# Transformer block with Gaussian token embedding, attention and routed mixture of experts

A Trainium2 kernel in raw Bass, and a series of changes to it. Each change is traced through the code, then its result is given.

The kernel embeds tokens through Gaussian centers, runs latent attention, routes tokens and applies a mixture of 64 experts, one phase per function. In `experts`, four sweeps of 1024 tokens each run 128 steps, one per expert and half-sweep of 512 tokens. The sync engine loads weights into a ring of four, GPSIMD splits them into `w_hi` and `w_lo`, the tensor engine fills `ps_h`, the scalar engine applies `Gelu` and the vector engine scales by the routing weight in `ps_c`. A second set of matmuls accumulates in `ps_y`; the result is turned back into `ps_c`, added to `h` into `y`, and stored. Within `experts`, counting semaphores order the handoffs between engines, and loop-carried waits are computed from the sweep and step indices.

## The inputs

The reference program's inputs, by name, type and shape:

~~~text
x: int32 [16, 256]
fside_BS_position: float32 [16, 256]
L0_tok_embeddings: float32 [3072, 128]
L0_tok_centers: float32 [3072]
L0_tok_log_variances: float32 [3072]
L0_attn_W_DQ: float32 [128, 64]
L0_attn_W_UQ: float32 [64, 256]
L0_attn_W_QR: float32 [64, 256]
L0_attn_W_DKV: float32 [128, 128]
L0_attn_W_UK: float32 [128, 64]
L0_attn_W_UV: float32 [128, 128]
L0_attn_W_KR: float32 [128, 64]
L0_attn_W_VR: float32 [128, 512]
L0_attn_W_O: float32 [512, 128]
L0_attn_q_ln_w: float32 [64]
L0_attn_kv_ln_w: float32 [128]
L0_attn_q_head_norm_w: float32 [64]
L0_attn_k_head_norm_w: float32 [64]
L0_ffn_w1: float32 [64, 128, 256]
L0_ffn_b1: float32 [64, 256]
L0_ffn_w2: float32 [64, 256, 128]
L0_ffn_b2: float32 [64, 128]
L0_ffn_router_w: float32 [128, 64]
L0_ffn_router_b: float32 [64]
~~~

## The kernel

This version passes the check below. Parts that the changes do not touch are left out, as marked.

~~~python
from contextlib import ExitStack
import numpy as np
import concourse.bass as bass
from concourse import mybir
F32 = mybir.dt.float32
F32R = mybir.dt.float32r
I32 = mybir.dt.int32
ACT = mybir.ActivationFunctionType
ALU = mybir.AluOpType
AX = mybir.AxisListType
P = 128
BATCH, SEQ, DIM = 16, 256, 128
TOKENS = BATCH * SEQ
TILES = TOKENS // P
CENTERS = 3072
CHUNKS = CENTERS // P
TOPK = 10
CHR_JUMP = 2.0
HEADS, KV, HD, DN, DR = 8, 2, 64, 32, 32
GROUP = HEADS // KV
LQ, LKV = 64, 128
EXPERTS, HIDDEN, ACTIVE = 64, 256, 42
DROPPED = EXPERTS - ACTIVE
RMS_EPS = 1e-6
LN_EPS = 1e-5
MARK = -3.0e38
MASKED = -1.0e30
GT = 512
SWEEP_TOKENS = 2 * GT
SWEEPS = TOKENS // SWEEP_TOKENS
WRING = 4
C_Q, C_KV, C_KR, C_COLS = 0, LQ, LQ + LKV, LQ + LKV + KV * DR + DIM
C_RES = C_COLS - DIM
NH = HEADS + KV
def after(eng, sem, value):
    if not isinstance(value, int) or value > 0:
        eng.wait_ge(sem, value)
def hold(eng, sem, value):
    eng.wait_ge(sem, value)
    if not isinstance(value, int):
        eng.nop(nofuse=True)
# ... lines 42 to 54 left out
def lm_tower(nc, tok, pos, emb, centers, logvar, w_dq, w_uq, w_qr, w_dkv, w_uk, w_uv, w_kr, w_vr, w_o,
             q_ln, kv_ln, q_hn, k_hn, w1, b1, w2, b2_rev, router_rev, router_b_rev, rope_cos, rope_sin, out):
    with ExitStack() as whole:
        def keep(name, shape, dt=F32):
            return whole.enter_context(nc.sbuf_tensor(name, shape, dt))
# ... lines 60 to 78 left out
        with ExitStack() as mid:
            qk = mid.enter_context(nc.sbuf_tensor("qk", [P, TILES, HEADS + KV, HD], F32))
            v_all = mid.enter_context(nc.sbuf_tensor("v_all", [P, TILES, KV * HD], F32))
            ss = mid.enter_context(nc.sbuf_tensor("ss", [P, TILES, 2], F32))
            hs = mid.enter_context(nc.sbuf_tensor("hs", [P, TILES, HEADS + KV], F32))
            with ExitStack() as first:
                c_raw = first.enter_context(nc.sbuf_tensor("c_raw", [P, TILES, C_COLS], F32))
# ... lines 86 to 88 left out
        with ExitStack() as last:
            x_hi = last.enter_context(nc.sbuf_tensor("x_hi", [P, TOKENS], F32R))
            x_lo = last.enter_context(nc.sbuf_tensor("x_lo", [P, TOKENS], F32R))
            comb_t = last.enter_context(nc.sbuf_tensor("comb_t", [P, TOKENS], F32R))
            route(nc, h, ident, ones_row, router_rev, router_b_rev, mv, rstd, x_hi, x_lo, comb_t)
            experts(nc, h, ident, pair_ident, x_hi, x_lo, comb_t, w1, b1, w2, b2_rev, out)
def setup(nc, tok, pos, w_dq, w_uq, w_qr, w_dkv, w_uk, w_uv, w_kr, w_vr, w_o, q_ln, kv_ln, q_hn, k_hn,
          rope_cos, rope_sin, ident, pair_ident, ones_row, causal, npos, w_latent, w_q, w_kv, w_out, k_scale,
          cos2, sin2):
    with ExitStack() as ctx:
        def sb(name, shape, dt=F32):
            return ctx.enter_context(nc.sbuf_tensor(name, shape, dt))
        def sem(name):
            return ctx.enter_context(nc.semaphore(name))
# ... lines 103 to 113 left out
        ps_pos = ctx.enter_context(nc.psum_tensor("ps_pos", [P, 512], F32))
        ps_vr = ctx.enter_context(nc.psum_tensor("ps_vr", [P, GROUP, P], F32))
        ps_m = ctx.enter_context(nc.psum_tensor("ps_m", [P, 512], F32))
# ... lines 117 to 163 left out
        def _(pool):
            pool.memset(ident[:], 0.0).then_inc(zeroed, 1)
            pool.memset(pair_ident[:], 0.0).then_inc(zeroed, 1)
            pool.memset(causal[:], 0.0).then_inc(zeroed, 1)
            pool.memset(ones_row[:], 1.0).then_inc(zeroed, 1)
            pool.wait_ge(zeroed, 4)
            pool.affine_select(out=ident[:], in_=ident[:], compare_op=ALU.not_equal, fill=1.0, base=0,
                               pattern=[[-1, P]], channel_multiplier=1).then_inc(masks, 1)
            pool.affine_select(out=causal[:], in_=causal[:], compare_op=ALU.is_ge, fill=MASKED, base=0,
                               pattern=[[-1, P]], channel_multiplier=1).then_inc(masks, 1)
            pool.affine_select(out=pair_ident[:], in_=pair_ident[:], compare_op=ALU.not_equal, fill=1.0, base=0,
                               pattern=[[-1, EXPERTS]], channel_multiplier=1).then_inc(masks, 1)
            pool.wait_ge(masks, 3)
            pool.affine_select(out=pair_ident[:], in_=pair_ident[:], compare_op=ALU.not_equal, fill=1.0,
                               base=-EXPERTS, pattern=[[-1, EXPERTS]], channel_multiplier=1).then_inc(masks, 1)
        @block.vector
        def _(dve):
            dve.wait_ge(rows_in, 32)
            dve.tensor_copy(tok_f[:], tok_rows[:]).then_inc(posf, 1)
            dve.wait_ge(posf, 1)
            dve.scalar_tensor_tensor(out=abs_rows[:], in0=tok_f[:], scalar=CHR_JUMP, in1=pos_rows[:],
                                     op0=ALU.mult, op1=ALU.add).then_inc(abs_ready, 1)
            dve.wait_ge(pos_t, 1)
            dve.tensor_scalar(npos[:], ps_pos[:, 0:TILES], -1.0, None, ALU.mult)
            dve.wait_ge(loads, 16 * n_loads)
            dve.tensor_scalar(w_q[:], wq_in[:], qln[:, 0:1], None, ALU.mult)
            dve.tensor_scalar(w_kv[:], wkv_in[:], kvln[:, 0:1], None, ALU.mult)
            dve.scalar_tensor_tensor(out=k_scale[:], in0=hn[:, 0:1], scalar=float(HD) ** -0.5, in1=hn[:, 1:2],
                                     op0=ALU.mult, op1=ALU.mult)
            dve.wait_ge(vr_turned, 1)
            dve.tensor_copy(vr_t[:], ps_vr[:]).then_inc(vr_copied, 1)
            dve.wait_ge(m_ready, 1)
            dve.tensor_copy(w_latent[:, LQ + LKV + KV * DR:], ps_m[:, 0:DIM])
        @block.tensor
        def _(pe):
            pe.wait_ge(masks, 4)
            pe.wait_ge(abs_ready, 1)
            pe.transpose(ps_pos[:, 0:TILES], abs_rows[:], ident[0:TILES, 0:TILES]).then_inc(pos_t, 1)
            pe.wait_ge(out_in, 16 * 2 * KV)
            for j in range(GROUP):
                last = pe.transpose(ps_vr[:, j, :], vr_in[:, j].rearrange("k g d -> k (g d)"), ident[:])
            last.then_inc(vr_turned, 1)
            pe.wait_ge(vr_copied, 1)
            for j in range(GROUP):
                last = pe.matmul(ps_m[:, 0:DIM], vr_t[:, j, :], w_out[:, j, :], start=(j == 0), stop=(j == GROUP - 1))
            last.then_inc(m_ready, 1)
def embed(nc, emb, centers, logvar, h, ident, npos, mv):
    PARTS = 2
    PC = CHUNKS // PARTS
    with ExitStack() as ctx:
        def sb(name, shape, dt=F32):
            return ctx.enter_context(nc.sbuf_tensor(name, shape, dt))
        def sem(name):
            return ctx.enter_context(nc.semaphore(name))
# ... lines 218 to 230 left out
        ps_t = [ctx.enter_context(nc.psum_tensor(f"ps_t{k}", [P, PC, P], F32)) for k in range(PARTS)]
        ps_h = ctx.enter_context(nc.psum_tensor("ps_h", [P, 2, 512], F32))
# ... lines 233 to 249 left out
        def _(sp):
            sp.dma_start(cent[:], centers.rearrange("(a n) -> a n", a=1).broadcast_to([P, CENTERS])).then_inc(loads, 16)
            sp.dma_start(neg_prec[:], logvar.rearrange("(a n) -> a n", a=1).broadcast_to([P, CENTERS])
                         ).then_inc(loads, 16)
            sp.dma_start(table[:], emb.rearrange("(c p) d -> p c d", p=P)).then_inc(table_in, 16)
        @block.scalar
        def _(act):
            act.wait_ge(loads, 32)
            act.activation(neg_prec[:], neg_prec[:], ACT.Exp, scale=-1.0).then_inc(prec_exp, 1)
            def copy_out(t):
                for k in range(PARTS):
                    act.wait_ge(turned, t * PARTS + (k + 1))
                    after(act, product, t)
                    act.activation(gauss_t[:, k], ps_t[k][:], ACT.Copy).then_inc(copied, 1)
            def step(t, b):
                after(act, z_read, t - 1)
                act.activation(z[:, b % 2, :], cent[:], ACT.Square, bias=npos[:, bass.ds(t, 1)]).then_inc(squared, 1)
                if not isinstance(t, int) or t >= 2:
                    copy_out(t - 2)
                act.wait_ge(z_ready, t + 1)
                act.activation(gauss[:, b % 2, :], z[:, b % 2, :], ACT.Exp).then_inc(gauss_ready, 1)
            in_pairs(act, step, TILES)
            copy_out(TILES - 2)
            copy_out(TILES - 1)
        @block.gpsimd
        def _(pool):
            pool.wait_ge(prec, 1)
            def step(t, b):
                pool.wait_ge(squared, t + 1)
                pool.tensor_tensor(z[:, b % 2, :], z[:, b % 2, :], neg_prec[:], ALU.mult).then_inc(z_ready, 1)
            in_pairs(pool, step, TILES)
# ... lines 281 to 312 left out
        def _(pe):
            pe.wait_ge(table_in, 16)
            def step(t, b):
                pe.wait_ge(chosen, t + 1)
                for k in range(PARTS):
                    after(pe, copied, (t - 1) * PARTS + (k + 1))
                    for c in range(PC):
                        at = (k * PC + c) * P
                        last = pe.transpose(ps_t[k][:, c, :], gauss[:, b, at:at + P], ident[:])
                    last.then_inc(turned, 1)
                after(pe, tile_done, t - 1)
                for k in range(PARTS):
                    pe.wait_ge(copied, t * PARTS + (k + 1))
                    for c in range(PC):
                        last = pe.matmul(ps_h[:, b, 0:DIM], gauss_t[:, k, c, :], table[:, k * PC + c, :],
                                         start=(k == 0 and c == 0), stop=(k == PARTS - 1 and c == PC - 1))
                last.then_inc(product, 1)
            in_pairs(pe, step, TILES)
def project(nc, h, ident, w_latent, mv, rstd, c_raw, ss):
    with ExitStack() as ctx:
        def sb(name, shape, dt=F32):
            return ctx.enter_context(nc.sbuf_tensor(name, shape, dt))
        def sem(name):
            return ctx.enter_context(nc.semaphore(name))
# ... lines 337 to 341 left out
        ps_x = ctx.enter_context(nc.psum_tensor("ps_x", [P, 2, 512], F32))
        ps_c = ctx.enter_context(nc.psum_tensor("ps_c", [P, 2, 512], F32))
# ... lines 344 to 354 left out
        def _(act):
            act.wait_ge(var_eps, 1)
            act.activation(root[:], shifted[:], ACT.Sqrt).then_inc(rooted, 1)
            def latents(t, b):
                act.wait_ge(projected, t + 1)
                act.activation(c_raw[:, t, :], ps_c[:, b, 0:C_COLS], ACT.Copy).then_inc(c_copied, 1)
                act.wait_ge(c_copied, t + 1)
                after(act, squared, t)
                act.activation(junk[:, C_Q:C_KV], c_raw[:, t, C_Q:C_KV], ACT.Square, accum_out=ss[:, t, 0:1])
                act.activation(junk[:, C_KV:C_KR], c_raw[:, t, C_KV:C_KR], ACT.Square, accum_out=ss[:, t, 1:2]
                               ).then_inc(squared, 1)
            def step(t, b):
                act.wait_ge(turned, t + 1)
                act.activation(x_t[:, b, :], ps_x[:, b, 0:P], ACT.Copy).then_inc(x_copied, 1)
                if not isinstance(t, int) or t >= 1:
                    latents(t - 1, 1 - b)
            in_pairs(act, step, TILES)
            latents(TILES - 1, 1)
        @block.vector
        def _(dve):
            dve.tensor_scalar(shifted[:], mv[:, :, 1], LN_EPS, None, ALU.add).then_inc(var_eps, 1)
            dve.wait_ge(rooted, 1)
            dve.reciprocal(rstd[:], root[:]).then_inc(rstd_ready, 1)
            dve.wait_ge(rstd_ready, 1)
            def add_residual(t):
                dve.wait_ge(c_copied, t + 1)
                dve.tensor_tensor(h[:, t, :], h[:, t, :], c_raw[:, t, C_RES:C_COLS], ALU.add)
            def step(t, b):
                after(dve, turned, t - 1)
                dve.tensor_scalar(xn[:, b, :], h[:, t, :], mv[:, t, 0:1], rstd[:, bass.ds(t, 1)], ALU.subtract,
                                  ALU.mult).then_inc(normed, 1)
                if not isinstance(t, int) or t >= 2:
                    add_residual(t - 2)
            in_pairs(dve, step, TILES)
            add_residual(TILES - 2)
            add_residual(TILES - 1)
        @block.tensor
        def _(pe):
            def product(t, b):
                pe.wait_ge(x_copied, t + 1)
                after(pe, c_copied, t - 1)
                pe.matmul(ps_c[:, b, 0:C_COLS], x_t[:, b, :], w_latent[:], start=True, stop=True
                          ).then_inc(projected, 1)
            def step(t, b):
                pe.wait_ge(normed, t + 1)
                after(pe, x_copied, t - 1)
                pe.transpose(ps_x[:, b, 0:P], xn[:, b, :], ident[:]).then_inc(turned, 1)
                if not isinstance(t, int) or t >= 1:
                    product(t - 1, 1 - b)
            in_pairs(pe, step, TILES)
            product(TILES - 1, 1)
def heads(nc, ident, w_q, w_kv, cos2, sin2, c_raw, ss, qk, v_all, hs):
    with ExitStack() as ctx:
        def sb(name, shape, dt=F32):
            return ctx.enter_context(nc.sbuf_tensor(name, shape, dt))
        def sem(name):
            return ctx.enter_context(nc.semaphore(name))
# ... lines 412 to 419 left out
        ps_ct = ctx.enter_context(nc.psum_tensor("ps_ct", [P, 2, 512], F32))
        ps_q = ctx.enter_context(nc.psum_tensor("ps_q", [P, 2, 512], F32))
        ps_kv = ctx.enter_context(nc.psum_tensor("ps_kv", [P, 2, 512], F32))
# ... lines 423 to 503 left out
def attend(nc, h, ident, causal, w_out, k_scale, qk, v_all, hs, mv):
    UNITS = 2 * BATCH
    with ExitStack() as ctx:
        def sb(name, shape, dt=F32):
            return ctx.enter_context(nc.sbuf_tensor(name, shape, dt))
        def sem(name):
            return ctx.enter_context(nc.semaphore(name))
# ... lines 511 to 524 left out
        ps_s = ctx.enter_context(nc.psum_tensor("ps_s", [P, HEADS, SEQ], F32))
        ps_p = ctx.enter_context(nc.psum_tensor("ps_p", [P, HEADS, P], F32))
        ps_qy = ctx.enter_context(nc.psum_tensor("ps_qy", [P, GROUP, P], F32))
        ps_ko = ctx.enter_context(nc.psum_tensor("ps_ko", [P, GROUP, P], F32))
# ... lines 529 to 544 left out
        y_ready = sem("y_ready")
        y_added = sem("y_added")
        mv_step = sem("mv_step")
        block = ctx.enter_context(nc.Block(name="attend"))
        def blocks_before(u, r):
            whole = u // 2 if isinstance(u, int) else (u - r % 2) // 2
            return whole * 3 + r % 2
# ... lines 552 to 561 left out
            def copy_o(u):
                act.wait_ge(mixed, u + 1)
                act.activation(o_t[:], ps_ko[:], ACT.Copy).then_inc(o_copied, 1)
# ... lines 565 to 602 left out
        def _(dve):
# ... lines 604 to 606 left out
            def copy_p(u, r, block_count, k):
                dve.wait_ge(p_turned, block_count + 1)
                dve.tensor_copy(p_t[:, k], ps_p[:]).then_inc(p_copied, 1)
            def invert(u, r):
                dve.wait_ge(exp_done, u + 1)
                dve.reciprocal(rinv[:, r, :], rowsum[:, r, :]).then_inc(rinv_ready, 1)
# ... lines 613 to 622 left out
            def add_y(u):
                link = chained(dve, mv_step, u * 2)
                dve.wait_ge(y_ready, u + 1)
                dve.tensor_tensor(h[:, u, :], h[:, u, :], ps_qy[:, 0, :], ALU.add).then_inc(y_added, 1)
                hold(dve, y_added, u + 1)
                link(dve.bn_stats(stats[:], h[:, u, :]))
                link(dve.bn_aggr(mvt[:], stats[:]))
# ... lines 630 to 650 left out
        def _(pe):
# ... lines 652 to 658 left out
            def turn_qk(u, r):
                q = r % 2
                pe.wait_ge(qk_normed, u + 1)
                after(pe, y_added, u - 2)
                after(pe, o_copied, u - 2)
                for j in range(GROUP):
# ... lines 665 to 707 left out
            for u in (UNITS - 2, UNITS - 1):
# ... lines 709 to 711 left out
                mix(u, u % 4, blocks_before(u, u))
                after(pe, y_added, u)
                project_out(u)
def route(nc, h, ident, ones_row, router_rev, router_b_rev, mv, rstd, x_hi, x_lo, comb_t):
    with ExitStack() as ctx:
        def sb(name, shape, dt=F32):
            return ctx.enter_context(nc.sbuf_tensor(name, shape, dt))
        def sem(name):
            return ctx.enter_context(nc.semaphore(name))
# ... lines 721 to 727 left out
        e1 = sb("e1", [P, 2, EXPERTS])
        s1 = sb("s1", [P, 2, 1])
        r1 = sb("r1", [P, 2, 1])
        neg_r1 = sb("neg_r1", [P, 2, 1])
        neg_p = sb("neg_p", [P, 2, EXPERTS])
        left = sb("left", [P, EXPERTS])
        low = sb("low", [P, 8])
        e2 = sb("e2", [P, 2, EXPERTS])
        top = sb("top", [P, EXPERTS])
        s2 = sb("s2", [P, 1])
        r2 = sb("r2", [P, 1])
        c_hi = sb("c_hi", [P, EXPERTS], F32R)
        c_pair = sb("c_pair", [P, 2, 2 * EXPERTS])
        ps_x = ctx.enter_context(nc.psum_tensor("r_ps_x", [P, 2, 512], F32))
        ps_l = ctx.enter_context(nc.psum_tensor("ps_l", [P, 2, 512], F32))
        ps_c = ctx.enter_context(nc.psum_tensor("r_ps_c", [P, 2, 512], F32))
        loads = sem("r_loads")
        var_eps = sem("r_var_eps")
        rooted = sem("r_rooted")
        rstd_ready = sem("r_rstd_ready")
        normed = sem("r_normed")
        turned = sem("r_turned")
        x_copied = sem("r_x_copied")
        hi_ready = sem("hi_ready")
        x_used = sem("x_used")
        logits = sem("logits")
        max_ready = sem("r_max_ready")
        exp_one = sem("exp_one")
        probs = sem("probs")
        exp_two = sem("exp_two")
        top_step = sem("top_step")
        pair_ready = sem("pair_ready")
        pair_turned = sem("pair_turned")
        pair_copied = sem("pair_copied")
        block = ctx.enter_context(nc.Block(name="route"))
        def cols(t):
            return bass.ds(t * P, P)
        @block.sync
        def _(sp):
            sp.dma_start(rw[:], router_rev).then_inc(loads, 16)
            sp.dma_start(rb[:], router_b_rev.rearrange("(a n) -> a n", a=1)).then_inc(loads, 16)
        @block.scalar
        def _(act):
            act.wait_ge(var_eps, 1)
            act.activation(root[:], shifted[:], ACT.Sqrt).then_inc(rooted, 1)
            def copy_x(t, b):
                act.wait_ge(turned, t + 1)
                after(act, x_used, t - 1)
                act.activation(x_s[:, b, :], ps_x[:, b, 0:P], ACT.Copy).then_inc(x_copied, 1)
                act.activation(x_hi[:, cols(t)], ps_x[:, b, 0:P], ACT.Copy).then_inc(hi_ready, 1)
            def first_exp(t, b):
                act.wait_ge(max_ready, t + 1)
                act.activation(e1[:, b, :], ps_l[:, b, 0:EXPERTS], ACT.Exp, bias=neg_max[:, b, :],
                               accum_out=s1[:, b, :]).then_inc(exp_one, 1)
            def second_exp(t, b):
                act.wait_ge(probs, t + 1)
                act.activation(e2[:, b, :], neg_p[:, b, :], ACT.Exp, bias=neg_r1[:, b, :], scale=-1.0
                               ).then_inc(exp_two, 1)
            def copy_pair(t, b):
                act.wait_ge(pair_turned, t + 1)
                act.activation(comb_t[:, cols(t)], ps_c[:, b, 0:P], ACT.Copy).then_inc(pair_copied, 1)
            def step(t, b):
                copy_x(t, b)
                if not isinstance(t, int) or t >= 2:
                    copy_pair(t - 2, b)
                first_exp(t, b)
                second_exp(t, b)
            in_pairs(act, step, TILES)
            copy_pair(TILES - 2, 0)
            copy_pair(TILES - 1, 1)
        @block.gpsimd
        def _(pool):
            def step(t, b):
                pool.wait_ge(hi_ready, t + 1)
                pool.tensor_tensor(x_lo[:, cols(t)], x_s[:, b, :], x_hi[:, cols(t)].bitcast(F32), ALU.subtract
                                   ).then_inc(x_used, 1)
            in_pairs(pool, step, TILES)
        @block.vector
        def _(dve):
            dve.tensor_scalar(shifted[:], mv[:, :, 1], LN_EPS, None, ALU.add).then_inc(var_eps, 1)
            dve.wait_ge(rooted, 1)
            dve.reciprocal(rstd[:], root[:]).then_inc(rstd_ready, 1)
            dve.wait_ge(rstd_ready, 1)
            def norm(t, b):
                after(dve, turned, t - 1)
                dve.tensor_scalar(xn[:, b, :], h[:, t, :], mv[:, t, 0:1], rstd[:, bass.ds(t, 1)], ALU.subtract,
                                  ALU.mult).then_inc(normed, 1)
            def probabilities(t, b):
                dve.wait_ge(logits, t + 1)
                dve.tensor_reduce(neg_max[:, b, :], ps_l[:, b, 0:EXPERTS], AX.X, ALU.max, negate=True
                                  ).then_inc(max_ready, 1)
                dve.wait_ge(exp_one, t + 1)
            def choose(t, b):
                link = chained(dve, top_step, t * STEPS)
                link(dve.reciprocal(r1[:, b, :], s1[:, b, :]))
                dve.tensor_scalar(neg_r1[:, b, :], r1[:, b, :], -1.0, None, ALU.mult)
                dve.tensor_scalar(neg_p[:, b, :], e1[:, b, :], r1[:, b, :], -1.0, ALU.mult, ALU.mult
                                  ).then_inc(probs, 1)
                hold(dve, probs, t + 1)
                src = neg_p[:, b, :]
                for taken in range(0, DROPPED, 8):
                    link(dve.max(low[:], src))
                    if DROPPED - taken < 8:
                        link(dve.memset(low[:, DROPPED - taken:8], MARK))
                    link(dve.match_replace(left[:], low[:], src, MARK))
                    src = left[:]
                dve.wait_ge(exp_two, t + 1)
                link(dve.scalar_tensor_tensor(out=top[:], in0=left[:], scalar=MARK, in1=e2[:, b, :], op0=ALU.is_gt,
                                              op1=ALU.mult, accum_out=s2[:]))
                link(dve.reciprocal(r2[:], s2[:]))
                link(dve.tensor_scalar(c_hi[:], top[:], r2[:, 0:1], None, ALU.mult))
                after(dve, pair_turned, t - 1)
                dve.tensor_copy(c_pair[:, b, 0:EXPERTS], c_hi[:].bitcast(F32))
                dve.scalar_tensor_tensor(out=c_pair[:, b, EXPERTS:], in0=top[:], scalar=r2[:, 0:1],
                                         in1=c_hi[:].bitcast(F32), op0=ALU.mult, op1=ALU.subtract
                                         ).then_inc(pair_ready, 1)
            STEPS = 1 + 2 * 3 + 1 + 3
            norm(0, 0)
            def step(t, b):
                probabilities(t, b)
                choose(t, b)
            def both(t, b):
                if not isinstance(t, int) or t >= 1:
                    step(t - 1, 1 - b)
            norm(1, 1)
            step(0, 0)
            with dve.Fori(1, TILES // 2) as i:
                for b in range(2):
                    norm(i * 2 + b, b)
                    step(i * 2 + b - 1, 1 - b)
            step(TILES - 1, 1)
        @block.tensor
        def _(pe):
            pe.wait_ge(loads, 32)
            def logit(t, b):
                pe.wait_ge(x_copied, t + 1)
                after(pe, exp_one, t - 1)
                pe.matmul(ps_l[:, b, 0:EXPERTS], x_s[:, b, :], rw[:], start=True, stop=False)
                pe.matmul(ps_l[:, b, 0:EXPERTS], ones_row[:], rb[:], start=False, stop=True).then_inc(logits, 1)
            def turn_pair(t, b):
                pe.wait_ge(pair_ready, t + 1)
                after(pe, pair_copied, t - 1)
                pe.transpose(ps_c[:, b, 0:P], c_pair[:, b, :], ident[:]).then_inc(pair_turned, 1)
            def step(t, r):
                b = r % 2
                pe.wait_ge(normed, t + 1)
                after(pe, hi_ready, t - 1)
                pe.transpose(ps_x[:, b, 0:P], xn[:, b, :], ident[:]).then_inc(turned, 1)
                logit(t, b)
                if not isinstance(t, int) or t >= 2:
                    turn_pair(t - 2, b)
            in_pairs(pe, step, TILES, 4)
            turn_pair(TILES - 2, 0)
            turn_pair(TILES - 1, 1)
def experts(nc, h, ident, pair_ident, x_hi, x_lo, comb_t, w1, b1, w2, b2_rev, out):
    LAG = 4
    STEPS = 2 * EXPERTS
    RING = LAG
    BODY = 2 * WRING
    ROUNDS = EXPERTS // WRING
    HC = HIDDEN // P
    with ExitStack() as ctx:
        def sb(name, shape, dt=F32):
            return ctx.enter_context(nc.sbuf_tensor(name, shape, dt))
        def sem(name):
            return ctx.enter_context(nc.semaphore(name))
        w_raw = sb("w_raw", [P, WRING, 2, HIDDEN])
        w_hi = sb("w_hi", [P, WRING, 2, HIDDEN], F32R)
        w_lo = sb("w_lo", [P, WRING, 2, HIDDEN], F32R)
        sel = sb("sel", [P, WRING, P], F32R)
        b1_rows = sb("b1_rows", [EXPERTS, HIDDEN])
        b1_t = sb("b1_t", [P, HC, EXPERTS])
        b2_raw = sb("b2_raw", [P, DIM])
        b2_hi = sb("b2_hi", [P, DIM], F32R)
        b2_lo = sb("b2_lo", [P, DIM], F32R)
        act_out = sb("act_out", [P, 2, HC, GT])
        scaled = sb("scaled", [P, RING, HC, GT])
        s_hi = sb("s_hi", [P, RING, HC, GT], F32R)
        s_lo = sb("s_lo", [P, RING, HC, GT], F32R)
        y_t = sb("y_t", [P, 2, GT])
        y = sb("y", [P, 2 * GT // P, DIM])
        ps_h = ctx.enter_context(nc.psum_tensor("f_ps_h", [P, 2, HC, GT], F32))
        ps_c = ctx.enter_context(nc.psum_tensor("f_ps_c", [P, 2, GT], F32))
        ps_y = ctx.enter_context(nc.psum_tensor("f_ps_y", [P, 2, GT], F32))
        b_loads = sem("b_loads")
        w_in = [sem(f"w_in{k}") for k in range(WRING)]
        b1_turned = sem("b1_turned")
        b1_ready = sem("b1_ready")
        b2_step = sem("b2_step")
        w_split = sem("w_split")
        hidden = sem("hidden")
        gelu_done = sem("gelu_done")
        scaled_ready = sem("scaled_ready")
        hi_ready = sem("s_hi_ready")
        lo_ready = sem("s_lo_ready")
        summed = sem("summed")
        hi_copied = sem("hi_copied")
        y_copied = sem("y_copied")
        y_turned = sem("y_turned")
        y_added = sem("f_y_added")
        stored = sem("stored")
        block = ctx.enter_context(nc.Block(name="experts"))
        y_tokens = out.rearrange("b s d -> (b s) d").rearrange("(w t p) d -> w p t d", w=SWEEPS, p=P)
        @block.sync
        def _(sp):
            sp.dma_start(b1_rows[:], b1).then_inc(b_loads, 16)
            sp.dma_start(b2_raw[0:EXPERTS, :], b2_rev).then_inc(b_loads, 16)
            sp.dma_start(b2_raw[EXPERTS:P, :], b2_rev).then_inc(b_loads, 16)
            def load(in_sweep, r):
                sp.dma_start(w_raw[:, r, 0, :], w1[in_sweep]).then_inc(w_in[r], 16)
                sp.dma_start(w_raw[:, r, 1, :].rearrange("p (c n) -> p c n", c=HC),
                             w2[in_sweep].rearrange("(c p) n -> p c n", p=P)).then_inc(w_in[r], 16)
            def store(w):
                sp.wait_ge(y_added, w + 1)
                sp.dma_start(y_tokens[w], y[:]).then_inc(stored, 16)
            for r in range(WRING):
                load(r, r)
            with sp.Fori(1, ROUNDS) as i:
                for r in range(WRING):
                    sp.wait_ge(w_split, i * WRING + (r - WRING + 1))
                    load(i * WRING + r, r)
            with sp.Fori(1, SWEEPS) as w:
                with sp.Fori(0, ROUNDS) as i:
                    for r in range(WRING):
                        sp.wait_ge(w_split, w * EXPERTS + i * WRING + (r - WRING + 1))
                        load(i * WRING + r, r)
                store(w - 1)
            store(SWEEPS - 1)
            sp.wait_ge(stored, 16 * SWEEPS)
        @block.gpsimd
        def _(pool):
            def split(e, in_sweep, r, loaded, reuse):
                pool.wait_ge(w_in[r], loaded)
                if reuse:
                    hold(pool, summed, e * 2 - (2 * WRING - 2))
                pool.tensor_copy(w_hi[:, r], w_raw[:, r]).then_inc(hi_copied, 1)
                pool.tensor_copy(sel[:, r, :], pair_ident[:, bass.ds(EXPERTS - 1 - in_sweep, 1)].broadcast_to([P, P]))
                pool.wait_ge(hi_copied, e + 1)
                pool.tensor_tensor(w_lo[:, r], w_raw[:, r], w_hi[:, r].bitcast(F32), ALU.subtract
                                   ).then_inc(w_split, 1)
            for r in range(WRING):
                split(r, r, r, 32, False)
            with pool.Fori(1, ROUNDS) as i:
                for r in range(WRING):
                    split(i * WRING + r, i * WRING + r, r, i * 32 + 32, True)
            with pool.Fori(1, SWEEPS) as w:
                with pool.Fori(0, ROUNDS) as i:
                    for r in range(WRING):
                        split(w * EXPERTS + i * WRING + r, i * WRING + r, r, w * (32 * ROUNDS) + i * 32 + 32, True)
        @block.scalar
        def _(act):
            def gelu(S, e, r):
                hold(act, hidden, S + 1)
                for c in range(HC):
                    last = act.activation(act_out[:, r % 2, c, :], ps_h[:, r % 2, c, :], ACT.Gelu,
                                          bias=b1_t[:, c, bass.ds(e, 1)])
                last.then_inc(gelu_done, 1)
            def high(S, r, reuse):
                act.wait_ge(scaled_ready, S + 1)
                if reuse:
                    act.wait_ge(summed, S - (LAG - 1))
                act.activation(s_hi[:, r % RING], scaled[:, r % RING], ACT.Copy).then_inc(hi_ready, 1)
            act.wait_ge(b1_ready, 1)
            with act.Fori(0, SWEEPS) as w:
                start = w * STEPS
                for r in range(BODY):
                    gelu(start + r, r // 2, r)
                    if r:
                        high(start + (r - 1), r - 1, r - 1 >= LAG)
                with act.Fori(1, STEPS // BODY) as i:
                    for r in range(BODY):
                        gelu(start + i * BODY + r, i * (BODY // 2) + r // 2, r)
                        high(start + i * BODY + (r - 1), (r - 1) % BODY, True)
                high(start + (STEPS - 1), BODY - 1, True)
                act.wait_ge(summed, start + STEPS)
                for g in range(2):
                    act.activation(y_t[:, g, :], ps_y[:, g, :], ACT.Copy).then_inc(y_copied, 1)
        @block.vector
        def _(dve):
            dve.wait_ge(b_loads, 48)
            dve.tensor_copy(b2_hi[:], b2_raw[:]).then_inc(b2_step, 1)
            dve.wait_ge(b2_step, 1)
            dve.tensor_tensor(b2_lo[:], b2_raw[:], b2_hi[:].bitcast(F32), ALU.subtract).then_inc(b2_step, 1)
            dve.wait_ge(b1_turned, 1)
            dve.tensor_copy(b1_t[:], ps_h[:, 0, 0, 0:HC * EXPERTS].rearrange("p (c e) -> p c e", c=HC)
                            ).then_inc(b1_ready, 1)
            def scale(S, r, reuse):
                b = r % 2
                if reuse:
                    dve.wait_ge(lo_ready, S - (RING - 1))
                dve.wait_ge(gelu_done, S + 1)
                dve.tensor_tensor(scaled[:, r % RING], act_out[:, b],
                                  ps_c[:, b, :].unsqueeze(1).broadcast_to([P, HC, GT]), ALU.mult
                                  ).then_inc(scaled_ready, 1)
            def low(S, r):
                dve.wait_ge(hi_ready, S + 1)
                dve.tensor_tensor(s_lo[:, r % RING], scaled[:, r % RING], s_hi[:, r % RING].bitcast(F32), ALU.subtract
                                  ).then_inc(lo_ready, 1)
            with dve.Fori(0, SWEEPS) as w:
                start = w * STEPS
                for r in range(BODY):
                    scale(start + r, r, r >= RING)
                    if r:
                        low(start + (r - 1), r - 1)
                with dve.Fori(1, STEPS // BODY) as i:
                    for r in range(BODY):
                        scale(start + i * BODY + r, r, True)
                        low(start + i * BODY + (r - 1), (r - 1) % BODY)
                low(start + (STEPS - 1), BODY - 1)
                dve.wait_ge(stored, w * 16)
                for g in range(2):
                    dve.wait_ge(y_turned, w * 2 + (g + 1))
                    last = dve.tensor_tensor(y[:, g * GT // P:(g + 1) * GT // P, :],
                                             h[:, bass.ds(w * (2 * GT // P) + g * (GT // P), GT // P), :],
                                             ps_c[:, g, :].rearrange("p (t d) -> p t d", d=DIM), ALU.add)
                last.then_inc(y_added, 1)
        @block.tensor
        def _(pe):
            pe.wait_ge(b_loads, 48)
            for c in range(HC):
                last = pe.transpose(ps_h[:, 0, 0, c * EXPERTS:(c + 1) * EXPERTS], b1_rows[:, c * P:(c + 1) * P],
                                    ident[0:EXPERTS, 0:EXPERTS])
            last.then_inc(b1_turned, 1)
            pe.wait_ge(b2_step, 2)
            pe.wait_ge(b1_ready, 1)
            def tokens(w, g):
                return bass.ds(w * SWEEP_TOKENS + g * GT, GT)
            def first(S, e, w, r, reuse):
                g, k = r % 2, r // 2
                if g == 0:
                    pe.wait_ge(w_split, e + 1)
                if reuse:
                    pe.wait_ge(scaled_ready, S - 1)
                pe.matmul(ps_c[:, g, :], sel[:, k, :], comb_t[:, tokens(w, g)], start=True, stop=True)
                for c in range(HC):
                    at = slice(c * P, (c + 1) * P)
                    pe.matmul(ps_h[:, g, c, :], w_hi[:, k, 0, at], x_hi[:, tokens(w, g)], start=True, stop=False)
                    pe.matmul(ps_h[:, g, c, :], w_hi[:, k, 0, at], x_lo[:, tokens(w, g)], start=False, stop=False)
                    last = pe.matmul(ps_h[:, g, c, :], w_lo[:, k, 0, at], x_hi[:, tokens(w, g)], start=False,
                                     stop=True)
                last.then_inc(hidden, 1)
            def second(S, r, last_step):
                g, k, slot = r % 2, r // 2, r % RING
                pe.wait_ge(lo_ready, S + 1)
                for c in range(HC):
                    at = slice(c * P, (c + 1) * P)
                    pe.matmul(ps_y[:, g, :], w_hi[:, k, 1, at], s_hi[:, slot, c, :], start=False, stop=False)
                    pe.matmul(ps_y[:, g, :], w_hi[:, k, 1, at], s_lo[:, slot, c, :], start=False, stop=False)
                    last = pe.matmul(ps_y[:, g, :], w_lo[:, k, 1, at], s_hi[:, slot, c, :], start=False,
                                     stop=last_step and c == HC - 1)
                last.then_inc(summed, 1)
            with pe.Fori(0, SWEEPS) as w:
                start = w * STEPS
                pe.wait_ge(y_added, w)
                for g in range(2):
                    pe.matmul(ps_y[:, g, :], b2_hi[:], comb_t[:, tokens(w, g)], start=True, stop=False)
                    pe.matmul(ps_y[:, g, :], b2_lo[:], comb_t[:, tokens(w, g)], start=False, stop=False)
                for r in range(BODY):
                    if r >= LAG:
                        second(start + (r - LAG), r - LAG, False)
                    first(start + r, w * EXPERTS + r // 2, w, r, r >= 2)
                with pe.Fori(1, STEPS // BODY) as i:
                    for r in range(BODY):
                        at = start + i * BODY
                        second(at + (r - LAG), (r - LAG) % BODY, False)
                        first(at + r, w * EXPERTS + i * (BODY // 2) + r // 2, w, r, True)
                for r in range(LAG):
                    second(start + (STEPS - LAG + r), BODY - LAG + r, r >= LAG - 2)
                for g in range(2):
                    pe.wait_ge(y_copied, w * 2 + (g + 1))
                    for t in range(GT // P):
                        last = pe.transpose(ps_c[:, g, t * P:(t + 1) * P], y_t[:, g, t * P:(t + 1) * P], ident[:])
                    last.then_inc(y_turned, 1)
_OUTS = [((BATCH, SEQ, DIM), "float32")]
def kernel(**inputs):
    import concourse.bacc as _bacc
    from concourse.bass_utils import run_bass_kernel_spmd as _run
    half = DR // 2
    inv_freq = 1.0 / 500000.0 ** (np.arange(0, DR, 2, dtype=np.float32) / DR)
    freqs = np.outer(np.arange(SEQ, dtype=np.float32), inv_freq)
    cos, sin = np.cos(freqs).astype(np.float32), np.sin(freqs).astype(np.float32)
    laid = {
        "tok": inputs["x"],
        "pos": inputs["fside_BS_position"],
        "emb": inputs["L0_tok_embeddings"],
        "centers": inputs["L0_tok_centers"],
        "logvar": inputs["L0_tok_log_variances"],
    }
    for name in ("W_DQ", "W_UQ", "W_QR", "W_DKV", "W_UK", "W_UV", "W_KR", "W_VR", "W_O", "q_ln_w", "kv_ln_w",
                 "q_head_norm_w", "k_head_norm_w"):
        laid[name.lower()] = inputs["L0_attn_" + name]
    laid["w1"] = inputs["L0_ffn_w1"]
    laid["b1"] = inputs["L0_ffn_b1"]
    laid["w2"] = inputs["L0_ffn_w2"]
    laid["b2_rev"] = np.asarray(inputs["L0_ffn_b2"])[::-1]
    laid["router_rev"] = np.asarray(inputs["L0_ffn_router_w"])[:, ::-1]
    laid["router_b_rev"] = np.asarray(inputs["L0_ffn_router_b"])[::-1]
    laid["rope_cos"] = cos
    laid["rope_sin"] = np.stack([-sin, sin])
    nc = _bacc.Bacc("TRN2", target_bir_lowering=False, num_devices=1)
    arrays, args = {}, []
    for name, value in laid.items():
        a = np.ascontiguousarray(value)
        arrays[f"in_{name}"] = a
        args.append(nc.dram_tensor(f"in_{name}", a.shape, mybir.dt.from_np(a.dtype), kind="ExternalInput").ap())
    out = nc.dram_tensor("out_0", _OUTS[0][0], F32, kind="ExternalOutput").ap()
    lm_tower(nc, *args, out)
    r = _run(nc, [arrays], core_ids=[0])
    return r.results[0]["out_0"]
~~~

## The check

Each version is built for the chip and then run in the instruction-level simulator with its race detector on. The run must end, and the outputs must be finite and agree with the reference within bounds. A version can fail by a data race (a PSUM bank conflict among them), a semaphore race, a deadlock, NaN or inf, wrong values, a read of memory that it has not written, or a refusal by the build. The simulator fills memory that was never written with NaN and refuses most reads of bytes that still belong to an earlier tile.

## Change 1, to the kernel above

~~~diff
--- before.py
+++ after.py
@@ -912,7 +912,6 @@
         b_loads = sem("b_loads")
         w_in = [sem(f"w_in{k}") for k in range(WRING)]
         b1_turned = sem("b1_turned")
-        b1_ready = sem("b1_ready")
         b2_step = sem("b2_step")
         w_split = sem("w_split")
         hidden = sem("hidden")
@@ -930,7 +929,7 @@
         y_tokens = out.rearrange("b s d -> (b s) d").rearrange("(w t p) d -> w p t d", w=SWEEPS, p=P)
         @block.sync
         def _(sp):
-            sp.dma_start(b1_rows[:], b1).then_inc(b_loads, 16)
+            sp.dma_start(b1_rows[:], b1).then_inc(stored, 16)
             sp.dma_start(b2_raw[0:EXPERTS, :], b2_rev).then_inc(b_loads, 16)
             sp.dma_start(b2_raw[EXPERTS:P, :], b2_rev).then_inc(b_loads, 16)
             def load(in_sweep, r):
@@ -938,7 +937,7 @@
                 sp.dma_start(w_raw[:, r, 1, :].rearrange("p (c n) -> p c n", c=HC),
                              w2[in_sweep].rearrange("(c p) n -> p c n", p=P)).then_inc(w_in[r], 16)
             def store(w):
-                sp.wait_ge(y_added, w + 1)
+                sp.wait_ge(y_added, w + 2)
                 sp.dma_start(y_tokens[w], y[:]).then_inc(stored, 16)
             for r in range(WRING):
                 load(r, r)
@@ -953,7 +952,7 @@
                         load(i * WRING + r, r)
                 store(w - 1)
             store(SWEEPS - 1)
-            sp.wait_ge(stored, 16 * SWEEPS)
+            sp.wait_ge(stored, 16 * (SWEEPS + 1))
         @block.gpsimd
         def _(pool):
             def split(e, in_sweep, r, loaded, reuse):
@@ -987,7 +986,7 @@
                 if reuse:
                     act.wait_ge(summed, S - (LAG - 1))
                 act.activation(s_hi[:, r % RING], scaled[:, r % RING], ACT.Copy).then_inc(hi_ready, 1)
-            act.wait_ge(b1_ready, 1)
+            act.wait_ge(y_added, 1)
             with act.Fori(0, SWEEPS) as w:
                 start = w * STEPS
                 for r in range(BODY):
@@ -1004,13 +1003,13 @@
                     act.activation(y_t[:, g, :], ps_y[:, g, :], ACT.Copy).then_inc(y_copied, 1)
         @block.vector
         def _(dve):
-            dve.wait_ge(b_loads, 48)
+            dve.wait_ge(b_loads, 32)
             dve.tensor_copy(b2_hi[:], b2_raw[:]).then_inc(b2_step, 1)
             dve.wait_ge(b2_step, 1)
             dve.tensor_tensor(b2_lo[:], b2_raw[:], b2_hi[:].bitcast(F32), ALU.subtract).then_inc(b2_step, 1)
             dve.wait_ge(b1_turned, 1)
             dve.tensor_copy(b1_t[:], ps_h[:, 0, 0, 0:HC * EXPERTS].rearrange("p (c e) -> p c e", c=HC)
-                            ).then_inc(b1_ready, 1)
+                            ).then_inc(y_added, 1)
             def scale(S, r, reuse):
                 b = r % 2
                 if reuse:
@@ -1034,7 +1033,7 @@
                         scale(start + i * BODY + r, r, True)
                         low(start + i * BODY + (r - 1), (r - 1) % BODY)
                 low(start + (STEPS - 1), BODY - 1)
-                dve.wait_ge(stored, w * 16)
+                dve.wait_ge(stored, w * 16 + 16)
                 for g in range(2):
                     dve.wait_ge(y_turned, w * 2 + (g + 1))
                     last = dve.tensor_tensor(y[:, g * GT // P:(g + 1) * GT // P, :],
@@ -1043,13 +1042,12 @@
                 last.then_inc(y_added, 1)
         @block.tensor
         def _(pe):
-            pe.wait_ge(b_loads, 48)
+            pe.wait_ge(stored, 16)
             for c in range(HC):
                 last = pe.transpose(ps_h[:, 0, 0, c * EXPERTS:(c + 1) * EXPERTS], b1_rows[:, c * P:(c + 1) * P],
                                     ident[0:EXPERTS, 0:EXPERTS])
             last.then_inc(b1_turned, 1)
             pe.wait_ge(b2_step, 2)
-            pe.wait_ge(b1_ready, 1)
             def tokens(w, g):
                 return bass.ds(w * SWEEP_TOKENS + g * GT, GT)
             def first(S, e, w, r, reuse):
@@ -1078,7 +1076,7 @@
                 last.then_inc(summed, 1)
             with pe.Fori(0, SWEEPS) as w:
                 start = w * STEPS
-                pe.wait_ge(y_added, w)
+                pe.wait_ge(y_added, w + 1)
                 for g in range(2):
                     pe.matmul(ps_y[:, g, :], b2_hi[:], comb_t[:, tokens(w, g)], start=True, stop=False)
                     pe.matmul(ps_y[:, g, :], b2_lo[:], comb_t[:, tokens(w, g)], start=False, stop=False)
~~~

The change removes `b1_ready`, counting the `b1_t` copy on `y_added` and the `b1_rows` load on `stored`, with the waits on `y_added`, `stored` and `b_loads` renumbered. Two things are to be checked: whether each `stored` wait is met only once `b1_rows` and every earlier store it stands for have landed, and whether each `y_added` wait counts the `b1_t` copy exactly once.

`SWEEPS` is 4096 / 1024 = 4. `stored` now receives five increments of 16: the `b1_rows` load, then stores 0 to 3. `store(0)` waits for `y_added` at 2, which needs sweep 0's closing add, and that add follows tensor work behind `pe.wait_ge(stored, 16)`. So only `b1_rows` can supply that 16. In sweep `w` the vector engine waits for `w * 16 + 16` before the add that releases `store(w)`, so the count is `b1_rows` plus stores 0 to `w - 1`, all landed. The closing wait of 80 covers all five. `b_loads` keeps two loads, exactly the 32 awaited.

`y_added` is raised only by the vector engine: once by the `b1_t` copy, then once per sweep. `act.wait_ge(y_added, 1)` therefore means `b1_t` is written before the first `gelu`. The tensor engine's `w + 1` is the copy plus `w` adds: in sweep 0 `ps_h` has been read before `first` writes it, and later `ps_c` has been read. `store(w)` waits for `w + 2`, the copy plus `w + 1` adds.

Verdict: it passes the check.

Result: the version passed the check.

## Change 2, on top of change 1

~~~diff
--- before.py
+++ after.py
@@ -912,6 +912,7 @@
         b_loads = sem("b_loads")
         w_in = [sem(f"w_in{k}") for k in range(WRING)]
         b1_turned = sem("b1_turned")
+        b1_ready = sem("b1_ready")
         b2_step = sem("b2_step")
         w_split = sem("w_split")
         hidden = sem("hidden")
@@ -937,7 +938,7 @@
                 sp.dma_start(w_raw[:, r, 1, :].rearrange("p (c n) -> p c n", c=HC),
                              w2[in_sweep].rearrange("(c p) n -> p c n", p=P)).then_inc(w_in[r], 16)
             def store(w):
-                sp.wait_ge(y_added, w + 2)
+                sp.wait_ge(y_added, w + 1)
                 sp.dma_start(y_tokens[w], y[:]).then_inc(stored, 16)
             for r in range(WRING):
                 load(r, r)
@@ -1009,7 +1010,7 @@
             dve.tensor_tensor(b2_lo[:], b2_raw[:], b2_hi[:].bitcast(F32), ALU.subtract).then_inc(b2_step, 1)
             dve.wait_ge(b1_turned, 1)
             dve.tensor_copy(b1_t[:], ps_h[:, 0, 0, 0:HC * EXPERTS].rearrange("p (c e) -> p c e", c=HC)
-                            ).then_inc(y_added, 1)
+                            ).then_inc(b1_ready, 1)
             def scale(S, r, reuse):
                 b = r % 2
                 if reuse:
@@ -1042,12 +1043,13 @@
                 last.then_inc(y_added, 1)
         @block.tensor
         def _(pe):
-            pe.wait_ge(stored, 16)
+            pe.wait_ge(b_loads, 48)
             for c in range(HC):
                 last = pe.transpose(ps_h[:, 0, 0, c * EXPERTS:(c + 1) * EXPERTS], b1_rows[:, c * P:(c + 1) * P],
                                     ident[0:EXPERTS, 0:EXPERTS])
             last.then_inc(b1_turned, 1)
             pe.wait_ge(b2_step, 2)
+            pe.wait_ge(b1_ready, 1)
             def tokens(w, g):
                 return bass.ds(w * SWEEP_TOKENS + g * GT, GT)
             def first(S, e, w, r, reuse):
@@ -1076,7 +1078,7 @@
                 last.then_inc(summed, 1)
             with pe.Fori(0, SWEEPS) as w:
                 start = w * STEPS
-                pe.wait_ge(y_added, w + 1)
+                pe.wait_ge(y_added, w)
                 for g in range(2):
                     pe.matmul(ps_y[:, g, :], b2_hi[:], comb_t[:, tokens(w, g)], start=True, stop=False)
                     pe.matmul(ps_y[:, g, :], b2_lo[:], comb_t[:, tokens(w, g)], start=False, stop=False)
~~~

The change brings back `b1_ready` for the `b1_t` copy and for a tensor-engine wait, lowers two `y_added` waits by one, and makes the tensor engine wait for 48 on `b_loads`. Two things are to be checked: whether the loads counted on `b_loads` add up to 48, and whether `y_added` can reach 1 before the scalar engine's first `gelu`.

Three loads open `experts`. In the version it starts from, `b1_rows` carries `.then_inc(stored, 16)`, and the diff leaves that line alone. Only the two `b2_raw` halves add to `b_loads`, so its total is 2 x 16 = 32. `pe.wait_ge(b_loads, 48)` is the tensor engine's first statement, and no later line adds the missing 16.

The transposes of `b1_rows` never issue, so `b1_turned` stays 0 and the vector engine stops at `dve.wait_ge(b1_turned, 1)`. GPSIMD splits four experts, then holds for `summed` at 4 * 2 - 6 = 2, which only the tensor engine raises. The sync engine needs `w_split` at 8 - 3 = 5 and it stays at 4.

The `b1_t` copy now counts on `b1_ready`, leaving only the end-of-sweep add on `y_added`. `act.wait_ge(y_added, 1)` still precedes the first `gelu`, and that add needs `gelu` output: a second deadlock. The tensor engine's wait bites first, because the vector engine never reaches the copy or `scale`, where that circle would close.

Verdict: it deadlocks.

Result: the version deadlocked.

~~~text
DeadlockException: Deadlock detected!
simulate(): machine quiescent with 10 timeline(s) still parked — deadlock:
  The program has branches, so an instruction said to be still to come may never run.
  Core 0: PE is stuck at I-3520 (Matmult, kernel.py:1048): b_loads (Sem181) is 32 and must be >= 48. Everything found on this core that adds to it has run; SP I-2750 (DMACopy, kernel.py:935) is the last in program order.
  Core 0: PL is stuck at I-2918 (EventSemaphore, just before kernel.py:963): summed (Sem195) is 0 and must be >= 2. PE I-3604 (Matmult, kernel.py:1076) would add 1, but comes 53 instructions after I-3520, where PE is stuck; 15 more instructions would add to it.
[cut]
~~~

## Change 3, to the kernel above

~~~diff
--- before.py
+++ after.py
@@ -1049,7 +1049,6 @@
                                     ident[0:EXPERTS, 0:EXPERTS])
             last.then_inc(b1_turned, 1)
             pe.wait_ge(b2_step, 2)
-            pe.wait_ge(b1_ready, 1)
             def tokens(w, g):
                 return bass.ds(w * SWEEP_TOKENS + g * GT, GT)
             def first(S, e, w, r, reuse):
@@ -1078,7 +1077,7 @@
                 last.then_inc(summed, 1)
             with pe.Fori(0, SWEEPS) as w:
                 start = w * STEPS
-                pe.wait_ge(y_added, w)
+                pe.wait_ge(y_added, w + 1)
                 for g in range(2):
                     pe.matmul(ps_y[:, g, :], b2_hi[:], comb_t[:, tokens(w, g)], start=True, stop=False)
                     pe.matmul(ps_y[:, g, :], b2_lo[:], comb_t[:, tokens(w, g)], start=False, stop=False)
~~~

The change drops the tensor engine's wait on `b1_ready` and raises its `y_added` wait at the top of each sweep from `w` to `w + 1`. Two things are to be checked: whether `y_added` can reach `w + 1` before the tensor engine starts sweep `w`, and whether the copy of `ps_h` into `b1_t` is finished before `first` writes `ps_h`.

In this code `y_added` has one source: `last.then_inc(y_added, 1)` after the two adds into `y` that close a sweep on the vector engine. The `b1_t` copy counts on `b1_ready` instead. Before sweep 0 `y_added` is therefore 0, while `pe.wait_ge(y_added, w + 1)` asks for 1 at `w` = 0. The add that would supply it closes sweep 0 itself.

The circle has three sides. The tensor engine stands before its first `first`, so `hidden` stays 0. The scalar engine has passed `act.wait_ge(b1_ready, 1)` and stops in `gelu(0)` at `hold(act, hidden, S + 1)`, needing 1, so `gelu_done` stays 0. The vector engine stops in `scale(0)` at `dve.wait_ge(gelu_done, S + 1)`, also needing 1, and its add lies behind that.

As to `ps_h`, the add comes after `scale`, which needs `gelu`, which needs `b1_ready`. A satisfied `y_added` wait would thus imply a finished copy. That order is intact, but `first` is never reached: the engines wait on one another forever.

Verdict: it deadlocks.

Result: the version deadlocked.

~~~text
DeadlockException: Deadlock detected!
simulate(): machine quiescent with 6 timeline(s) still parked — deadlock:
  Core 0: PE waits for DVE, DVE waits for ACT, ACT waits for PE.
  The program has branches, so an instruction said to be still to come may never run.
  Core 0: PE is stuck at I-4054 (FusedRegOps, just before kernel.py:1082): f_y_added (Sem199) is 0 and must be >= 1. DVE I-3504 (TensorTensor, kernel.py:1040) would add 1, but comes 61 instructions after I-3360, where DVE is stuck.
  Core 0: DVE is stuck at I-3360 (TensorTensor, kernel.py:1019): gelu_done (Sem191) is 0 and must be >= 1. ACT I-3131 (Activation, kernel.py:982) would add 1, but comes 3 instructions after I-3129, where ACT is stuck; 15 more instructions would add to it.
[cut]
~~~

## Change 4, on top of change 1

~~~diff
--- before.py
+++ after.py
@@ -952,7 +952,7 @@
                         load(i * WRING + r, r)
                 store(w - 1)
             store(SWEEPS - 1)
-            sp.wait_ge(stored, 16 * (SWEEPS + 1))
+            sp.wait_ge(stored, 16 * SWEEPS)
         @block.gpsimd
         def _(pool):
             def split(e, in_sweep, r, loaded, reuse):
~~~

The change lowers the sync engine's closing wait on `stored` from `16 * (SWEEPS + 1)` to `16 * SWEEPS`. Two things are to be checked: whether the closing wait covers the last store of `y` as well as everything else counted on `stored`, and whether the vector engine's `stored` wait in each sweep still covers the previous store before `y` is overwritten.

In the version it starts from, `stored` counts the `b1_rows` load as well as the stores. With `SWEEPS` = 4 that is five transfers of 16, reaching 80. The closing wait is now 16 * 4 = 64, which is `b1_rows` plus stores 0, 1 and 2. `store(SWEEPS - 1)` is issued once `y_added` reaches 5, after the vector engine in sweep 3 has already waited for `stored` at 3 * 16 + 16 = 64. The closing wait is thus satisfied before the last store is even issued, and it covers nothing of that store.

The vector engine's `dve.wait_ge(stored, w * 16 + 16)` is untouched. In sweep `w` it counts `b1_rows` and stores 0 to `w - 1`, so the previous store has finished reading `y` before `y` is overwritten.

The fault is at the end. The last wait on `stored` anywhere is for 64, and the last store takes it from 64 to 80. No engine is ordered after that increment, so the program can end with the last 1024 tokens of `out` still in flight.

Verdict: it fails with a semaphore race.

Result: the version failed with a semaphore race.

~~~text
SemaphoreRace: The program ends on core 0 but no engine of the core is ordered after these semaphore increments. Wait for each on core 0 before the program ends (a plain Pool drain also waits for Pool's own DMAs):
  semaphore $199 stored: SP (I-2879) (incremented it to 80)
~~~
